# A change to a kernel

A Trainium2 kernel in raw Bass. Each change is traced through the code before it is run; then its result is given, and at the end why.

## The inputs

The reference program's inputs, by name, type and shape:

~~~text
x: float32 [16, 512, 128]
adj: int32 [16, 512, 512]
L0_gnn_Wqkv: float32 [384, 128]
L0_gnn_bqkv: float32 [384]
L0_gnn_Wo: float32 [128, 128]
L0_gnn_bo: float32 [128]
L0_gnn_ln1_g: float32 [128]
L0_gnn_ln1_b: float32 [128]
L0_gnn_W1: float32 [512, 128]
L0_gnn_b1: float32 [512]
L0_gnn_W2: float32 [128, 512]
L0_gnn_b2: float32 [128]
L0_gnn_ln2_g: float32 [128]
L0_gnn_ln2_b: float32 [128]
L1_gnn_adj: float32 [1]
L1_gnn_weight: float32 [4, 128, 128]
L1_gnn_bias: float32 [128]
L2_gnn_W: float32 [128, 128]
L2_gnn_a: float32 [256, 1]
L3_gnn_W: float32 [128, 128]
L3_gnn_b: float32 [128]
L3_gnn_a: float32 [4, 64]
~~~

## The kernel

This version passes the check below. Parts that the changes do not touch are left out, as marked.

~~~python
import numpy as np
import concourse.bass as bass
from concourse import mybir
from contextlib import ExitStack
B, N, D = 16, 512, 128
P = 128
C = N // P
H0, DH = 8, 16
G0 = 2
DFF = 512
F = DFF // P
R = 4
H3, DC = 4, 32
EPS = 1e-5
ALPHA = 0.2
NEG_INF = -9000000000000000.0
NEG_L0 = -1.0e30
BIG = 3.0e38
START = 1
SCALE = float(DH) ** -0.5
WORK = (["q", "k", "v", "ctx0", "ctx1", "ctxT", "wo", "x1T"] + [f"up{f}" for f in range(F)]
        + ["down", "y0T"] + [f"yw{c}" for c in range(C)] + ["rel", "relT", "y1T", "wh", "s2", "pv2", "y2T", "h3",
                                                           "s3", "pv3"])
TILES0 = [(0, h, c) for h in range(H0) for c in range(C)]
TILES2 = [(2, 0, c) for c in range(C)]
TILES3 = [(3, h, c) for h in range(H3) for c in range(C)]
TILES = TILES0 + TILES2 + TILES3
SCORES = TILES0 + [(2, 0)] + [(3, h) for h in range(H3)]
LN = 6
def build(nc, x, xT, adj, adjT, wqT, wkT, wvT, bq, bk, bv, woT, bo, w1T, b1, w2T, b2, ln1g, ln1b, ln2g, ln2b,
          rel_w, rel_b, w2g, w2gT, a2g, w3T, w3, b3c, b3r, a3, out):
    f32, bf16, i32 = mybir.dt.float32, mybir.dt.bfloat16, mybir.dt.int32
    ALU, ACT = mybir.AluOpType, mybir.ActivationFunctionType
    with ExitStack() as ctx:
        def sb(name, shape, dt=f32):
            return ctx.enter_context(nc.sbuf_tensor(name, shape, dt))
        def sem(name):
            return ctx.enter_context(nc.semaphore(name))
        def bank(name, shape=(P, 512)):
            return ctx.enter_context(nc.psum_tensor(name, list(shape), f32))
        wq_s, wk_s = sb("wq_s", [P, P]), sb("wk_s", [P, P])
        bq_s, bk_s = sb("bq_s", [P, 1]), sb("bk_s", [P, 1])
        wv_s, bv_s = sb("wv_s", [P, P]), sb("bv_s", [P, P])
# ... lines 44 to 52 left out
        LOADS = [(wq_s, wqT), (wk_s, wkT), (bq_s, bq), (bk_s, bk), (wv_s, wvT), (bv_s, bv), (wo_s, woT), (bo_s, bo),
                 (w1_s, w1T), (b1_s, b1), (w2_s, w2T), (b2_s, b2), (ln1g_s, ln1g), (ln1b_s, ln1b), (ln2g_s, ln2g),
                 (ln2b_s, ln2b), (relw_s, rel_w), (relb_s, rel_b), (w2g_s, w2g), (w2gT_s, w2gT), (a2_s, a2g),
                 (w3T_s, w3T), (w3_s, w3), (b3c_s, b3c), (b3r_s, b3r), (a3_s, a3)]
        ident = sb("ident", [P, P])
        offdiag = sb("offdiag", [P, C, 512], bf16)
        half_neg = sb("half_neg", [P, C])
        b3w = sb("b3w", [P, P])
        wa_s = sb("wa_s", [P, 2 + 2 * H3])
        wd_s = sb("wd_s", [P, 1 + H3, P])
        c3 = sb("c3", [P, 2 * H3])
        c3s = sb("c3s", [P, H3])
        xT_s, x_s = sb("xT_s", [P, 512]), sb("x_s", [P, C, P])
        adj_s, adjT_s = sb("adj_s", [P, C, 512], i32), sb("adjT_s", [P, C, 512], i32)
        bias0, bias2, bias3 = (sb(f"bias{k}", [P, C, 512], bf16) for k in (0, 2, 3))
        relT = sb("relT", [P, R, C, 512], bf16)
        qT, kT = sb("qT", [P, 512]), sb("kT", [P, 512])
        bqs = sb("bqs", [P, 1])
        head_rows = sb("head_rows", [P, H0])
        V = sb("V", [P, C * H0, 32])
        masked = sb("masked", [P, 2, 512])
        probs = sb("probs", [P, 2, 512])
        probsT_flat = sb("probsT", [P, 2 * 4 * C * 512])
        probsT = probsT_flat.rearrange("p (u h c i) -> p u h c i", u=2, h=4, c=C)
        leaky = sb("leaky", [P, 2, 512])
        aux = sb("aux", [P, 4, 512])
        targets_line = sb("targets_line", [P, 2, 512])
        qh = aux
        targets, line = aux[:, 0:2, :], aux[:, 2:4, :]
        negmax, den, rden = (sb(n, [P, len(TILES)]) for n in ("negmax", "den", "rden"))
        ctx_s = sb("ctx_s", [P, G0, 512])
        rden0 = sb("rden0", [P, G0, C, 4])
        ctxn, ctxnT = sb("ctxn", [P, C, H0, DH]), sb("ctxnT", [P, 512])
        waited = sb("waited", [P, 8])
        t_s, u_s = sb("t_s", [P, C, P]), sb("u_s", [P, C, P])
        stats, mv = sb("stats", [P, C, 6]), sb("mv", [P, C, 2])
        vare, rstd = sb("vare", [P, C]), sb("rstd", [P, C])
        x1, x1T, hT = sb("x1", [P, C, P]), sb("x1T", [P, 512]), sb("hT", [P, F, 512])
        y0T = y1T = y2T = x1T
        x2 = sb("x2", [P, C, P])
        y0 = sb("y0", [P, C, P])
        yrest = leaky
        ysplit = probsT_flat[:, C * 512:C * 512 + C * 3 * R * P // 2].bitcast(bf16)\
            .rearrange("p (c s n) -> p c s n", c=C, s=3)
        adjmax = ysplit[:, :, 0, :]
        relo = pv3_s = ctxnT
        y1 = sb("y1", [P, C, P])
        wh = sb("wh", [P, C, P])
        s_c = sb("s_c", [P, C, 1 + H3])
        y2 = sb("y2", [P, C, P])
        h3 = wh
        y3 = sb("y3", [P, C, P])
        scores = [bank(f"scores_ps{k}") for k in range(2)]
        tr = [bank(f"tr_ps{k}") for k in range(2)]
        acc = bank("acc_ps")
        work = [bank(f"work_ps{k}") for k in range(3)]
        weights_loaded = sem("weights_loaded")
        pool_const, dve_const, prep_ps, prep_sb = (sem(n) for n in ("pool_const", "dve_const", "prep_ps", "prep_sb"))
        xT_loaded, x_loaded, adj_loaded = sem("xT_loaded"), sem("x_loaded"), sem("adj_loaded")
        masks_ready, x_used = sem("masks_ready"), sem("x_used")
        qh_ready = sem("qh_ready")
        work_done = sem("work_done")
        work_out = [sem(f"work_out{k}") for k in range(3)]
        scores_done = sem("scores_done")
        d_copied = sem("d_copied")
        line_done = sem("line_done")
        masked_done = sem("masked_done")
# ... lines 120 to 128 left out
        STARTED = [masks_ready, x_used, *work_out, masked_done, exp_done, turned, probsT_act, probsT_dve, acc_out,
                   ylo, d_copied, y3_free]
        NT, NW = len(TILES), len(WORK)
        def uses(b, name):
            n = WORK.index(name)
            return work_out[n % 3], START + b * len(range(n % 3, NW, 3)) + n // 3
        def out_of(b, name):
            s, n = uses(b, name)
            return s, n + 1
        def before(b, total, n, slots=2):
            return START + b * total + max(n - slots + 1, 0)
        block = ctx.enter_context(nc.Block())
        def flat(t):
            return t.rearrange("p c d -> p (c d)")
        def chunks(t):
            return t.rearrange("p (c d) -> p c d", c=C)
        def each_chunk(row):
            return row[:].unsqueeze(1).broadcast_to([P, C, P])
        @block.sync
        def _(sp):
            for dst, src in LOADS:
                sp.dma_start(dst[:], src).then_inc(weights_loaded, 16)
            with sp.Fori(0, B) as b:
                sp.wait_ge(masks_ready, START + b)
                sp.dma_start(adj_s[:], adj[b].rearrange("(c p) j -> p c j", p=P)).then_inc(adj_loaded, 16)
                sp.dma_start(adjT_s[:], adjT[b].rearrange("(c p) j -> p c j", p=P)).then_inc(adj_loaded, 16)
                sp.wait_ge(x_used, START + b)
                sp.dma_start(xT_s[:], xT[b]).then_inc(xT_loaded, 16)
                sp.dma_start(x_s[:], x[b].rearrange("(c p) d -> p c d", p=P)).then_inc(x_loaded, 16)
            sp.wait_ge(masks_ready, START + B)
            sp.dma_start(adj_s[:], adj[0].rearrange("(c p) j -> p c j", p=P)).then_inc(adj_loaded, 16)
            sp.dma_start(adjT_s[:], adjT[0].rearrange("(c p) j -> p c j", p=P)).then_inc(adj_loaded, 16)
            sp.wait_ge(stored, B * 16)
        @block.gpsimd
        def _(pool):
            for s in STARTED:
                nc.gpsimd.sem_inc(s, START)
            nc.gpsimd.memset(ident[:], 0.0).then_inc(pool_const, 1)
            nc.gpsimd.memset(offdiag[:], NEG_L0).then_inc(pool_const, 1)
            nc.gpsimd.memset(half_neg[:], -0.5).then_inc(pool_const, 1)
            pool.wait_ge(pool_const, 3)
            nc.gpsimd.affine_select(out=ident[:], in_=ident[:], compare_op=ALU.not_equal, fill=1.0, base=0,
                                    pattern=[[-1, P]], channel_multiplier=1).then_inc(pool_const, 1)
            nc.gpsimd.affine_select(out=offdiag[:], in_=offdiag[:], compare_op=ALU.not_equal, fill=0.0, base=0,
                                    pattern=[[P, C], [-1, 512]], channel_multiplier=1).then_inc(pool_const, 1)
            nc.gpsimd.memset(head_rows[:], 1.0).then_inc(pool_const, 1)
            pool.wait_ge(pool_const, 6)
            nc.gpsimd.affine_select(out=head_rows[:], in_=head_rows[:], compare_op=ALU.is_ge, fill=0.0, base=0,
                                    pattern=[[-DH, H0]], channel_multiplier=1).then_inc(pool_const, 1)
            pool.wait_ge(pool_const, 7)
            nc.gpsimd.affine_select(out=head_rows[:], in_=head_rows[:], compare_op=ALU.is_ge, fill=0.0, base=DH - 1,
                                    pattern=[[DH, H0]], channel_multiplier=-1).then_inc(pool_const, 1)
            pool.wait_ge(pool_const, 8)
            def heads(b):
                pool.wait_ge(*out_of(b, "q"))
                for h in range(H0):
                    if h >= 4:
                        pool.wait_ge(scores_done, b * len(SCORES) + C * (h - 3))
                    nc.gpsimd.tensor_tensor(qh[:, h % 4, :], qT[:], head_rows[:, h:h + 1].broadcast_to([P, 512]),
                                            ALU.mult).then_inc(qh_ready, 1)
            def power(b, n):
                pool.wait_ge(ln_var, b * LN + n + 1)
                nc.gpsimd.tensor_tensor(rstd[:], vare[:], half_neg[:], ALU.pow).then_inc(ln_rstd, 1)
            def lines(b, tiles, first, bias):
                pool.wait_ge(masks_ready, START + b + 1)
                for t, (layer, h, c) in enumerate(tiles):
                    n = SCORES.index((layer, h)) - len(TILES0)
                    pool.wait_ge(d_copied, START + b * (1 + H3) + n + 1)
                    pool.wait_ge(masked_done, START + b * NT + first + max(t - 1, 0))
                    nc.gpsimd.tensor_tensor(line[:, t % 2, :], targets_line[:, n % 2, :], bias[:, c, :], ALU.add)\
                        .then_inc(line_done, 1)
            def layers(b):
                for n in range(4):
                    power(b, n)
                lines(b, TILES2, len(TILES0), bias2)
                power(b, 4)
                lines(b, TILES3, len(TILES0) + C, bias3)
                power(b, 5)
            def store(b):
                pool.wait_ge(ln_out, b * LN + LN)
                pool.dma_start(out[b].rearrange("(c p) d -> p c d", p=P), y3[:]).then_inc(stored, 16)
            heads(0)
            with pool.Fori(0, B - 1) as b:
                layers(b)
                store(b)
                heads(b + 1)
                pool.wait_ge(stored, b * 16 + 16)
                nc.gpsimd.sem_inc(y3_free, 1)
            layers(B - 1)
            store(B - 1)
        @block.tensor
        def _(pe):
            pe.wait_ge(weights_loaded, 16 * len(LOADS))
            pe.wait_ge(dve_const, 3)
            pe.wait_ge(pool_const, 5)
            nc.tensor.matmul(work[0][:, 0:2], w2gT_s[:], a2_s[:], start=True, stop=True)
            nc.tensor.matmul(work[0][:, 2:2 + 2 * H3], w3_s[:], a3_s[:], start=True, stop=True)
            nc.tensor.matmul(work[0][:, 16:16 + 2 * H3], b3w[:], a3_s[:], start=True, stop=True).then_inc(prep_ps, 1)
            pe.wait_ge(prep_sb, 1)
            with pe.Fori(0, B) as b:
                def begin(name):
                    pe.wait_ge(*uses(b, name))
                    return work[WORK.index(name) % 3]
                def transposes(name, src):
                    w = begin(name)
                    for c in range(C):
                        ins = nc.tensor.transpose(w[:, c * P:(c + 1) * P], src(c), ident[:])
                    ins.then_inc(work_done, 1)
                def project(name, xt, w_s):
                    w = begin(name)
                    for c in range(C):
                        ins = nc.tensor.matmul(w[:, c * P:(c + 1) * P], xt[:, c * P:(c + 1) * P], w_s,
                                               start=True, stop=True)
                    ins.then_inc(work_done, 1)
                def turn(t):
                    pe.wait_ge(exp_done, START + b * NT + t + 1)
                    pe.wait_ge((probsT_act, probsT_dve)[t % 2], START + b * (NT // 2) + t // 2)
                    for c in range(C):
                        ins = nc.tensor.transpose(tr[t % 2][:, c * P:(c + 1) * P],
                                                  probs[:, t % 2, c * P:(c + 1) * P], ident[:])
                    ins.then_inc(turned, 1)
                def probsT_full(tiles):
                    pe.wait_ge(probsT_act, START + b * (NT // 2) + tiles // 2)
                    pe.wait_ge(probsT_dve, START + b * (NT // 2) + tiles // 2)
                def pv(n, buf, tiles, value):
                    probsT_full(tiles)
                    pe.wait_ge(acc_out, START + b * 3 + n)
                    for c in range(C):
                        for h in range(4):
                            ins = nc.tensor.matmul(acc[32 * h:32 * h + 32, :], value(c, h), probsT[:, buf, h, c, :],
                                                   start=(c == 0), stop=(c == C - 1), tile_position=(0, 32 * h))
                    ins.then_inc(acc_done, 1)
                pe.wait_ge(xT_loaded, b * 16 + 16)
                for name, w_s in (("q", wq_s), ("k", wk_s)):
                    w = begin(name)
                    nc.tensor.matmul(w[:], w_s[:], xT_s[:], start=True, stop=True).then_inc(work_done, 1)
                project("v", xT_s, wv_s[:])
                for name in ("k", "v"):
                    pe.wait_ge(*out_of(b, name))
                n0 = len(TILES0)
                for t in range(n0 + 2):
                    if t < n0:
                        _l, h, c = TILES0[t]
                        if c == 0:
                            pe.wait_ge(qh_ready, b * H0 + h + 1)
                        pe.wait_ge(masked_done, before(b, NT, t))
                        nc.tensor.matmul(scores[t % 2][:], qh[:, h % 4, c * P:(c + 1) * P], kT[:],
                                         start=True, stop=True).then_inc(scores_done, 1)
                    if t >= 2:
                        turn(t - 2)
                    if t == n0 // 2 + 3:
                        pv(0, 0, n0 // 2, lambda c, h: V[:, c * H0 + h, :])
                pv(1, 1, n0, lambda c, h: V[:, c * H0 + 4 + h, :])
                for g in range(G0):
                    pe.wait_ge(acc_out, START + b * 3 + g + 1)
                    transposes(f"ctx{g}", lambda c: ctx_s[:, g, c * P:(c + 1) * P])
                pe.wait_ge(*out_of(b, "ctx0"))
                pe.wait_ge(*out_of(b, "ctx1"))
                transposes("ctxT", lambda c: ctxn[:, c, :, :].rearrange("p h d -> p (h d)"))
                pe.wait_ge(*out_of(b, "ctxT"))
                project("wo", ctxnT, wo_s[:])
                pe.wait_ge(ln_out, b * LN + 1)
                transposes("x1T", lambda c: x1[:, c, :])
                pe.wait_ge(*out_of(b, "x1T"))
                for f in range(F):
                    w = begin(f"up{f}")
                    nc.tensor.matmul(w[:], w1_s[:, f * P:(f + 1) * P], x1T[:], start=True, stop=True)\
                        .then_inc(work_done, 1)
                for f in range(F):
                    pe.wait_ge(*out_of(b, f"up{f}"))
                w = begin("down")
                for c in range(C):
                    for f in range(F):
                        ins = nc.tensor.matmul(w[:, c * P:(c + 1) * P], hT[:, f, c * P:(c + 1) * P], w2_s[:, f, :],
                                               start=(f == 0), stop=(f == F - 1))
                ins.then_inc(work_done, 1)
                pe.wait_ge(ln_out, b * LN + 3)
                transposes("y0T", lambda c: y0[:, c, :])
# ... lines 307 to 328 left out
                def attend(first, tiles, xt, s_name, wh_name, w_s, s_cols):
                    project(wh_name, xt, w_s)
                    w = begin(s_name)
                    k = s_cols.stop - s_cols.start
                    for c in range(C):
                        ins = nc.tensor.matmul(w[:, c * k:c * k + k], xt[:, c * P:(c + 1) * P], wa_s[:, s_cols],
                                               start=True, stop=True)
                    ins.then_inc(work_done, 1)
                    def targets_of(head):
                        n = SCORES.index(tiles[C * head][:2])
                        pe.wait_ge(masked_done, START + b * NT + n0)
                        pe.wait_ge(d_copied, START + b * (1 + H3) + max(n - n0 - 1, 0))
                        nc.tensor.matmul(scores[n % 2][:], wd_s[:, n - n0, :], xt[:], start=True,
                                         stop=True).then_inc(scores_done, 1)
                    targets_of(0)
                    for t in range(len(tiles) + 1):
                        if t % C == 0 and t + C < len(tiles):
                            targets_of(t // C + 1)
                        if t >= 1:
                            turn(first + t - 1)
# ... lines 349 to 355 left out
                for c in range(C):
                    for cj in range(C):
                        ins = nc.tensor.matmul(w[:, c * P:(c + 1) * P], probsT[:, 0, 0, cj, c * P:(c + 1) * P],
                                               wh[:, cj, :], start=(cj == 0), stop=(cj == C - 1))
                ins.then_inc(work_done, 1)
                pe.wait_ge(ln_out, b * LN + 5)
                transposes("y2T", lambda c: y2[:, c, :])
                pe.wait_ge(*out_of(b, "y2T"))
                attend(n0 + C, TILES3, y2T, "s3", "h3", w3T_s[:], slice(2, 2 + H3))
                pe.wait_ge(*out_of(b, "h3"))
                pv(2, 1, NT, lambda c, h: h3[:, c, h * DC:(h + 1) * DC])
                pe.wait_ge(acc_out, START + b * 3 + 3)
                transposes("pv3", lambda c: pv3_s[:, c * P:(c + 1) * P])
        @block.scalar
        def _(act):
            act.wait_ge(weights_loaded, 16 * len(LOADS))
            act.wait_ge(prep_sb, 1)
            with act.Fori(0, B) as b:
                def take(name):
                    n = WORK.index(name)
                    act.wait_ge(work_done, b * NW + n + 1)
                    return work[n % 3], work_out[n % 3]
                def copy(name, dst):
                    w, read = take(name)
                    nc.scalar.activation(dst, w[:], ACT.Copy).then_inc(read, 1)
                def exps(t):
                    act.wait_ge(masked_done, START + b * NT + t + 1)
                    act.wait_ge(turned, before(b, NT, t))
                    nc.scalar.activation(probs[:, t % 2, :], masked[:, t % 2, :], ACT.Exp, bias=negmax[:, t:t + 1],
                                         scale=-1.0, accum_out=den[:, t:t + 1]).then_inc(exp_done, 1)
                def evacuate(t, buf):
                    act.wait_ge(turned, START + b * NT + t + 1)
                    _l, h, c = TILES[t]
                    nc.scalar.activation(probsT[:, buf, h % 4, :, c * P:(c + 1) * P],
                                         tr[t % 2].rearrange("p (c i) -> p c i", c=C), ACT.Copy)\
                        .then_inc(probsT_act, 1)
                def sums(n, dst):
                    act.wait_ge(acc_done, b * 3 + n + 1)
                    nc.scalar.activation(dst, acc[:], ACT.Copy).then_inc(acc_out, 1)
                w, read = take("q")
                nc.scalar.activation(qT[:], w[:], ACT.Identity, bias=bqs[:], scale=SCALE).then_inc(read, 1)
                w, read = take("k")
                nc.scalar.activation(kT[:], w[:], ACT.Identity, bias=bk_s[:]).then_inc(read, 1)
                n0 = len(TILES0)
                for t in range(n0 + 2):
                    if t < n0:
                        exps(t)
                    if t >= 2 and t % 2 == 0:
                        evacuate(t - 2, (t - 2) // 16)
                    if t == n0 // 2 + 5:
                        sums(0, ctx_s[:, 0, :])
                sums(1, ctx_s[:, 1, :])
                copy("ctxT", ctxnT[:])
                copy("x1T", x1T[:])
                for f in range(F):
                    w, read = take(f"up{f}")
                    nc.scalar.activation(hT[:, f, :], w[:], ACT.Relu, bias=b1_s[:, f:f + 1]).then_inc(read, 1)
                copy("y0T", y0T[:])
                for c in range(C + 1):
                    if c < C:
                        act.wait_ge(work_done, b * NW + WORK.index(f"yw{c}") + 1)
                        nc.scalar.activation(ysplit[:, c, 0, :], work[WORK.index(f"yw{c}") % 3][:], ACT.Copy)\
                            .then_inc(yhi, 1)
                    if c >= 1:
                        act.wait_ge(*out_of(b, f"yw{c - 1}"))
                        nc.scalar.activation(ysplit[:, c - 1, 1, :], yrest[:, (c - 1) % 2, :], ACT.Copy)\
                            .then_inc(ymid, 1)
                w, read = take("rel")
                nc.scalar.activation(relo[:], w[:], ACT.Identity, bias=relb_s[:]).then_inc(read, 1)
                def attend(first, tiles, k0, buf):
                    def copy_targets(head):
                        n = SCORES.index(tiles[C * head][:2]) - n0
                        act.wait_ge(scores_done, b * len(SCORES) + n0 + n + 1)
                        act.wait_ge(masked_done, START + b * NT + n0 + C * max(n - 1, 0))
                        nc.scalar.activation(targets[:, n % 2, :], scores[n % 2][:], ACT.Copy)
                        nc.scalar.activation(targets_line[:, n % 2, :], scores[n % 2][:], ACT.Copy,
                                             scale=ALPHA / (1 - ALPHA))\
                            .then_inc(d_copied, 1)
                    copy_targets(0)
                    for t in range(len(tiles) + 1):
                        if t % C == 1 and t + C - 1 < len(tiles):
                            copy_targets(t // C + 1)
                        if t < len(tiles):
                            exps(first + t)
                        if t >= 1 and (t - 1) % 2 == 0:
                            evacuate(first + t - 1, buf)
                copy("y1T", y1T[:])
                copy("wh", wh[:])
                attend(n0, TILES2, 0, 0)
                copy("y2T", y2T[:])
                attend(n0 + C, TILES3, 1, 1)
                sums(2, pv3_s[:])
        @block.vector
        def _(dve):
            nc.vector.memset(V[:], 1.0).then_inc(dve_const, 1)
            dve.wait_ge(weights_loaded, 16 * len(LOADS))
            nc.vector.tensor_scalar(bqs[:], bq_s[:], SCALE, None, ALU.mult).then_inc(dve_const, 1)
            nc.vector.tensor_copy(b3w[:], b3c_s[:].broadcast_to([P, P])).then_inc(dve_const, 1)
            dve.wait_ge(prep_ps, 1)
            nc.vector.tensor_copy(wa_s[:], work[0][:, 0:2 + 2 * H3]).then_inc(dve_const, 1)
            nc.vector.tensor_copy(c3[:], work[0][:, 16:16 + 2 * H3]).then_inc(dve_const, 1)
            dve.wait_ge(dve_const, 5)
            nc.vector.tensor_copy(wd_s[:, 0, :], wa_s[:, 1:2].broadcast_to([P, P])).then_inc(dve_const, 1)
            for h in range(H3):
                k = 2 + H3 + h
                nc.vector.tensor_copy(wd_s[:, 1 + h, :], wa_s[:, k:k + 1].broadcast_to([P, P])).then_inc(dve_const, 1)
            nc.vector.tensor_tensor(c3s[:], c3[:, 0:H3], c3[:, H3:2 * H3], ALU.add).then_inc(prep_sb, 1)
            dve.wait_ge(prep_sb, 1)
            dve.wait_ge(pool_const, 5)
            dve.wait_ge(adj_loaded, 32)
            nc.vector.tensor_tensor(adjmax, adj_s[:], adjT_s[:], ALU.max).then_inc(dve_chain, 1)
            dve.wait_ge(dve_chain, 1)
            nc.vector.scalar_tensor_tensor(bias0[:], adjmax, 0.0, offdiag[:], ALU.is_le, ALU.mult)\
                .then_inc(dve_chain, 1)
            dve.wait_ge(dve_chain, 2)
            with dve.Fori(0, B) as b:
                nc.vector.sem_clear(dve_chain)
                chain = [0]
                def link(ins):
                    chain[0] += 1
                    ins.then_inc(dve_chain, 1)
                def linked():
                    dve.wait_ge(dve_chain, chain[0])
                def take(name):
                    n = WORK.index(name)
                    dve.wait_ge(work_done, b * NW + n + 1)
                    return work[n % 3], work_out[n % 3]
                def layernorm(n, src, dst, gain=None, shift=None):
                    linked()
                    for c in range(C):
                        link(nc.vector.bn_stats(stats[:, c, :], src[:, c, :]))
                    linked()
                    for c in range(C):
                        link(nc.vector.bn_aggr(mv[:, c, :], stats[:, c, :]))
                    linked()
                    nc.vector.tensor_scalar(vare[:], mv[:, :, 1], EPS, None, ALU.add).then_inc(ln_var, 1)
                    dve.wait_ge(ln_rstd, b * LN + n + 1)
                    if gain is None:
                        for c in range(C):
                            ins = nc.vector.tensor_scalar(dst[:, c, :], src[:, c, :], mv[:, c, 0:1], rstd[:, c:c + 1],
                                                          ALU.subtract, ALU.mult)
                            if c < C - 1:
                                link(ins)
                        ins.then_inc(ln_out, 1)
                    else:
                        for c in range(C):
                            link(nc.vector.tensor_scalar(dst[:, c, :], src[:, c, :], mv[:, c, 0:1], rstd[:, c:c + 1],
                                                         ALU.subtract, ALU.mult))
                        linked()
                        link(nc.vector.tensor_tensor(dst[:], dst[:], each_chunk(gain), ALU.mult))
                        linked()
                        nc.vector.tensor_tensor(dst[:], dst[:], each_chunk(shift), ALU.add).then_inc(ln_out, 1)
                w, read = take("v")
                nc.vector.tensor_tensor(V.rearrange("p (c h) k -> p c h k", c=C)[:, :, :, 0:DH],
                                        w.rearrange("p (c h d) -> p c h d", c=C, h=H0),
                                        bv_s.rearrange("p (h d) -> p h d", h=H0).unsqueeze(1)
                                        .broadcast_to([P, C, H0, DH]), ALU.add).then_inc(read, 1)
                linked()
                def mask(t, src, bias, scale=1.0):
                    nc.vector.tensor_tensor_reduce(out=masked[:, t % 2, :], in0=src, in1=bias, scale=-scale, scalar=BIG,
                                                   op0=ALU.add, op1=ALU.min, accum_out=negmax[:, t:t + 1])\
                        .then_inc(masked_done, 1)
                def evacuate(t, buf):
                    dve.wait_ge(turned, START + b * NT + t + 1)
                    _l, h, c = TILES[t]
                    nc.vector.tensor_copy(probsT[:, buf, h % 4, :, c * P:(c + 1) * P],
                                          tr[t % 2].rearrange("p (c i) -> p c i", c=C)).then_inc(probsT_dve, 1)
                def other_mask(k):
                    if k == 0:
                        link(nc.vector.tensor_scalar(bias2[:], adj_s[:], 0.0, NEG_INF, ALU.is_le, ALU.mult))
                    elif k == 1:
                        link(nc.vector.tensor_scalar(bias3[:], adj_s[:], 1.0, NEG_INF, ALU.not_equal, ALU.mult))
                    else:
                        ins = nc.vector.tensor_scalar(relT[:, k - 2, :, :], adjT_s[:], float(k - 1), None,
                                                      ALU.is_equal)
                        if k < 1 + R:
                            link(ins)
                        else:
                            ins.then_inc(masks_ready, 1)
# ... lines 535 to 556 left out
                w, read = take("wo")
                nc.vector.tensor_tensor(flat(u_s), w[:], flat(t_s), ALU.add).then_inc(read, 1)
                dve.wait_ge(*out_of(b, "wo"))
                layernorm(0, u_s, x1, ln1g_s, ln1b_s)
                dve.wait_ge(ln_out, b * LN + 1)
                link(nc.vector.tensor_tensor(t_s[:], x1[:], each_chunk(b2_s), ALU.add))
                linked()
                w, read = take("down")
                nc.vector.tensor_tensor(flat(u_s), w[:], flat(t_s), ALU.add).then_inc(read, 1)
                dve.wait_ge(*out_of(b, "down"))
                layernorm(1, u_s, x2, ln2g_s, ln2b_s)
                dve.wait_ge(ln_out, b * LN + 2)
                nc.vector.tensor_tensor(flat(t_s), flat(x_s), flat(x2), ALU.add).then_inc(x_used, 1)
                dve.wait_ge(x_used, START + b + 1)
                layernorm(2, t_s, y0)
                for c in range(C + 1):
# ... lines 573 to 588 left out
                def attend(first, tiles, k0, buf):
                    for t in range(len(tiles) + 2):
                        if t < len(tiles):
                            _l, h, c = tiles[t]
                            n = SCORES.index(tiles[t][:2]) - n0
                            dve.wait_ge(d_copied, START + b * (1 + H3) + n + 1)
                            dve.wait_ge(exp_done, START + b * NT + first + max(t - 1, 0))
                            dve.wait_ge(line_done, b * len(TILES2 + TILES3) + first - n0 + t + 1)
                            link(nc.vector.tensor_scalar(leaky[:, t % 2, :], targets[:, n % 2, :],
                                                         s_c[:, c, k0 + h:k0 + h + 1], 0.0, ALU.add, ALU.max))
                            linked()
                            mask(first + t, leaky[:, t % 2, :], line[:, t % 2, :], 1 - ALPHA)
                        if t >= 2 and (t - 2) % 2 == 1:
                            evacuate(first + t - 2, buf)
# ... lines 603 to 645 left out
def kernel(**inputs):
# ... lines 647 to 650 left out
    def rows(a):
        return np.broadcast_to(a, (P, a.size))
    a3 = v["L3_gnn_a"]
# ... lines 654 to 670 left out
    }
    nc = bacc.Bacc("TRN2", target_bir_lowering=False, num_devices=1)
    data, args = {}, []
    for name, a in arrays.items():
        data[f"{name}_in"] = np.ascontiguousarray(a)
        args.append(nc.dram_tensor(f"{name}_in", a.shape, mybir.dt.from_np(a.dtype), kind="ExternalInput").ap())
    args.append(nc.dram_tensor("out", v["x"].shape, mybir.dt.float32, kind="ExternalOutput").ap())
    build(nc, *args)
    return run_bass_kernel_spmd(nc, [data], core_ids=[0]).results[0]["out"]
~~~

## The check

Each version is built for the chip and then run in the instruction-level simulator with its race detector on. The run must end, and the outputs must be finite and agree with the reference within bounds. A version can fail by a data race, a semaphore race, a deadlock, NaN or inf, wrong values, a read of memory that it has not written, or a refusal by the build. The simulator fills memory that was never written with NaN and refuses most reads of bytes that still belong to an earlier tile.

## Change 1, to the kernel above

~~~diff
--- before.py
+++ after.py
@@ -18,7 +18,7 @@
 BIG = 3.0e38
 START = 1
 SCALE = float(DH) ** -0.5
-WORK = (["q", "k", "v", "ctx0", "ctx1", "ctxT", "wo", "x1T"] + [f"up{f}" for f in range(F)]
+WORK = (["ctx0", "ctx1", "ctxT", "wo", "q", "k", "v", "x1T"] + [f"up{f}" for f in range(F)]
         + ["down", "y0T"] + [f"yw{c}" for c in range(C)] + ["rel", "relT", "y1T", "wh", "s2", "pv2", "y2T", "h3",
                                                            "s3", "pv3"])
 TILES0 = [(0, h, c) for h in range(H0) for c in range(C)]
@@ -27,8 +27,10 @@
 TILES = TILES0 + TILES2 + TILES3
 SCORES = TILES0 + [(2, 0)] + [(3, h) for h in range(H3)]
 LN = 6
+PRODUCTS = [(0, 0), (0, 1), (1, 0), (1, 1), (0, 2), (2, 0), (1, 2), (2, 1)]
+assert len(PRODUCTS) * DH == P
 def build(nc, x, xT, adj, adjT, wqT, wkT, wvT, bq, bk, bv, woT, bo, w1T, b1, w2T, b2, ln1g, ln1b, ln2g, ln2b,
-          rel_w, rel_b, w2g, w2gT, a2g, w3T, w3, b3c, b3r, a3, out):
+          rel_w, rel_b, w2g, w2gT, a2g, w3T, w3, b3c, b3r, a3, parts_d, out):
     f32, bf16, i32 = mybir.dt.float32, mybir.dt.bfloat16, mybir.dt.int32
     ALU, ACT = mybir.AluOpType, mybir.ActivationFunctionType
     with ExitStack() as ctx:
@@ -56,7 +58,7 @@
                  (w3T_s, w3T), (w3_s, w3), (b3c_s, b3c), (b3r_s, b3r), (a3_s, a3)]
         ident = sb("ident", [P, P])
         offdiag = sb("offdiag", [P, C, 512], bf16)
-        half_neg = sb("half_neg", [P, C])
+        half_neg, one = sb("half_neg", [P, C]), sb("one", [P, 1])
         b3w = sb("b3w", [P, P])
         wa_s = sb("wa_s", [P, 2 + 2 * H3])
         wd_s = sb("wd_s", [P, 1 + H3, P])
@@ -66,9 +68,8 @@
         adj_s, adjT_s = sb("adj_s", [P, C, 512], i32), sb("adjT_s", [P, C, 512], i32)
         bias0, bias2, bias3 = (sb(f"bias{k}", [P, C, 512], bf16) for k in (0, 2, 3))
         relT = sb("relT", [P, R, C, 512], bf16)
-        qT, kT = sb("qT", [P, 512]), sb("kT", [P, 512])
+        stack = sb("stack", [P, 2, H0, 512], bf16)
         bqs = sb("bqs", [P, 1])
-        head_rows = sb("head_rows", [P, H0])
         V = sb("V", [P, C * H0, 32])
         masked = sb("masked", [P, 2, 512])
         probs = sb("probs", [P, 2, 512])
@@ -77,10 +78,12 @@
         leaky = sb("leaky", [P, 2, 512])
         aux = sb("aux", [P, 4, 512])
         targets_line = sb("targets_line", [P, 2, 512])
-        qh = aux
+        qk = targets_line
         targets, line = aux[:, 0:2, :], aux[:, 2:4, :]
+        parts = aux.rearrange("p a i -> p (a i)")[:, 0:3 * 512].bitcast(bf16).rearrange("p (s q i) -> p s q i", s=3, q=2)
+        qk_rest = leaky
         negmax, den, rden = (sb(n, [P, len(TILES)]) for n in ("negmax", "den", "rden"))
-        ctx_s = sb("ctx_s", [P, G0, 512])
+        ctx_s = leaky
         rden0 = sb("rden0", [P, G0, C, 4])
         ctxn, ctxnT = sb("ctxn", [P, C, H0, DH]), sb("ctxnT", [P, 512])
         waited = sb("waited", [P, 8])
@@ -89,17 +92,17 @@
         vare, rstd = sb("vare", [P, C]), sb("rstd", [P, C])
         x1, x1T, hT = sb("x1", [P, C, P]), sb("x1T", [P, 512]), sb("hT", [P, F, 512])
         y0T = y1T = y2T = x1T
-        x2 = sb("x2", [P, C, P])
+        x2 = u_s
         y0 = sb("y0", [P, C, P])
         yrest = leaky
         ysplit = probsT_flat[:, C * 512:C * 512 + C * 3 * R * P // 2].bitcast(bf16)\
             .rearrange("p (c s n) -> p c s n", c=C, s=3)
         adjmax = ysplit[:, :, 0, :]
         relo = pv3_s = ctxnT
-        y1 = sb("y1", [P, C, P])
+        y1 = x1
         wh = sb("wh", [P, C, P])
         s_c = sb("s_c", [P, C, 1 + H3])
-        y2 = sb("y2", [P, C, P])
+        y2 = y0
         h3 = wh
         y3 = sb("y3", [P, C, P])
         scores = [bank(f"scores_ps{k}") for k in range(2)]
@@ -110,7 +113,9 @@
         pool_const, dve_const, prep_ps, prep_sb = (sem(n) for n in ("pool_const", "dve_const", "prep_ps", "prep_sb"))
         xT_loaded, x_loaded, adj_loaded = sem("xT_loaded"), sem("x_loaded"), sem("adj_loaded")
         masks_ready, x_used = sem("masks_ready"), sem("x_used")
-        qh_ready = sem("qh_ready")
+        first_ps, first_sb = sem("first_ps"), sem("first_sb")
+        split_step = sem("split_step")
+        parts_stored, stack_loaded = sem("parts_stored"), sem("stack_loaded")
         work_done = sem("work_done")
         work_out = [sem(f"work_out{k}") for k in range(3)]
         scores_done = sem("scores_done")
@@ -148,16 +153,35 @@
         def _(sp):
             for dst, src in LOADS:
                 sp.dma_start(dst[:], src).then_inc(weights_loaded, 16)
-            with sp.Fori(0, B) as b:
-                sp.wait_ge(masks_ready, START + b)
+            def load_adj(b):
                 sp.dma_start(adj_s[:], adj[b].rearrange("(c p) j -> p c j", p=P)).then_inc(adj_loaded, 16)
                 sp.dma_start(adjT_s[:], adjT[b].rearrange("(c p) j -> p c j", p=P)).then_inc(adj_loaded, 16)
-                sp.wait_ge(x_used, START + b)
-                sp.dma_start(xT_s[:], xT[b]).then_inc(xT_loaded, 16)
+            def load_x(b):
                 sp.dma_start(x_s[:], x[b].rearrange("(c p) d -> p c d", p=P)).then_inc(x_loaded, 16)
-            sp.wait_ge(masks_ready, START + B)
-            sp.dma_start(adj_s[:], adj[0].rearrange("(c p) j -> p c j", p=P)).then_inc(adj_loaded, 16)
-            sp.dma_start(adjT_s[:], adjT[0].rearrange("(c p) j -> p c j", p=P)).then_inc(adj_loaded, 16)
+            def stack_parts(b):
+                sp.wait_ge(split_step, b * 4 + 4)
+                sp.dma_start(parts_d, parts[:]).then_inc(parts_stored, 16)
+                sp.wait_ge(parts_stored, b * 16 + 16)
+                for k, pair in enumerate(PRODUCTS):
+                    for side, part in enumerate(pair):
+                        sp.dma_start(stack[k * DH:(k + 1) * DH, side, :, :],
+                                     parts_d[:, part, side, :].rearrange("(h d) i -> d h i", d=DH))\
+                            .then_inc(stack_loaded, 16)
+            def ahead(b, following):
+                sp.wait_ge(masks_ready, START + b + 1)
+                load_adj(following)
+                sp.dma_start(xT_s[:], xT[following]).then_inc(xT_loaded, 16)
+                stack_parts(b + 1)
+            sp.dma_start(xT_s[:], xT[0]).then_inc(xT_loaded, 16)
+            load_adj(0)
+            load_x(0)
+            stack_parts(0)
+            with sp.Fori(0, B - 1) as b:
+                ahead(b, b + 1)
+                sp.wait_ge(x_used, START + b + 1)
+                load_x(b + 1)
+            ahead(B - 1, 0)
+            sp.wait_ge(stack_loaded, (B + 1) * 16 * 2 * len(PRODUCTS))
             sp.wait_ge(stored, B * 16)
         @block.gpsimd
         def _(pool):
@@ -171,21 +195,17 @@
                                     pattern=[[-1, P]], channel_multiplier=1).then_inc(pool_const, 1)
             nc.gpsimd.affine_select(out=offdiag[:], in_=offdiag[:], compare_op=ALU.not_equal, fill=0.0, base=0,
                                     pattern=[[P, C], [-1, 512]], channel_multiplier=1).then_inc(pool_const, 1)
-            nc.gpsimd.memset(head_rows[:], 1.0).then_inc(pool_const, 1)
+            nc.gpsimd.memset(one[:], 1.0).then_inc(pool_const, 1)
             pool.wait_ge(pool_const, 6)
-            nc.gpsimd.affine_select(out=head_rows[:], in_=head_rows[:], compare_op=ALU.is_ge, fill=0.0, base=0,
-                                    pattern=[[-DH, H0]], channel_multiplier=1).then_inc(pool_const, 1)
-            pool.wait_ge(pool_const, 7)
-            nc.gpsimd.affine_select(out=head_rows[:], in_=head_rows[:], compare_op=ALU.is_ge, fill=0.0, base=DH - 1,
-                                    pattern=[[DH, H0]], channel_multiplier=-1).then_inc(pool_const, 1)
-            pool.wait_ge(pool_const, 8)
-            def heads(b):
-                pool.wait_ge(*out_of(b, "q"))
-                for h in range(H0):
-                    if h >= 4:
-                        pool.wait_ge(scores_done, b * len(SCORES) + C * (h - 3))
-                    nc.gpsimd.tensor_tensor(qh[:, h % 4, :], qT[:], head_rows[:, h:h + 1].broadcast_to([P, 512]),
-                                            ALU.mult).then_inc(qh_ready, 1)
+            ones = one[:].unsqueeze(1).broadcast_to([P, 2, 512])
+            def split(b):
+                nc.gpsimd.tensor_tensor(parts[:, 0], qk[:], ones, ALU.mult).then_inc(split_step, 1)
+                pool.wait_ge(split_step, b * 4 + 1)
+                nc.gpsimd.tensor_tensor(qk_rest[:], qk[:], parts[:, 0], ALU.subtract).then_inc(split_step, 1)
+                pool.wait_ge(split_step, b * 4 + 2)
+                nc.gpsimd.tensor_tensor(parts[:, 1], qk_rest[:], ones, ALU.mult).then_inc(split_step, 1)
+                pool.wait_ge(split_step, b * 4 + 3)
+                nc.gpsimd.tensor_tensor(parts[:, 2], qk_rest[:], parts[:, 1], ALU.subtract).then_inc(split_step, 1)
             def power(b, n):
                 pool.wait_ge(ln_var, b * LN + n + 1)
                 nc.gpsimd.tensor_tensor(rstd[:], vare[:], half_neg[:], ALU.pow).then_inc(ln_rstd, 1)
@@ -198,7 +218,11 @@
                     nc.gpsimd.tensor_tensor(line[:, t % 2, :], targets_line[:, n % 2, :], bias[:, c, :], ALU.add)\
                         .then_inc(line_done, 1)
             def layers(b):
-                for n in range(4):
+                power(b, 0)
+                for name in ("q", "k"):
+                    pool.wait_ge(*out_of(b, name))
+                split(b + 1)
+                for n in range(1, 4):
                     power(b, n)
                 lines(b, TILES2, len(TILES0), bias2)
                 power(b, 4)
@@ -207,11 +231,11 @@
             def store(b):
                 pool.wait_ge(ln_out, b * LN + LN)
                 pool.dma_start(out[b].rearrange("(c p) d -> p c d", p=P), y3[:]).then_inc(stored, 16)
-            heads(0)
+            pool.wait_ge(first_sb, 2)
+            split(0)
             with pool.Fori(0, B - 1) as b:
                 layers(b)
                 store(b)
-                heads(b + 1)
                 pool.wait_ge(stored, b * 16 + 16)
                 nc.gpsimd.sem_inc(y3_free, 1)
             layers(B - 1)
@@ -225,6 +249,14 @@
             nc.tensor.matmul(work[0][:, 2:2 + 2 * H3], w3_s[:], a3_s[:], start=True, stop=True)
             nc.tensor.matmul(work[0][:, 16:16 + 2 * H3], b3w[:], a3_s[:], start=True, stop=True).then_inc(prep_ps, 1)
             pe.wait_ge(prep_sb, 1)
+            pe.wait_ge(xT_loaded, 16)
+            for w, w_s in zip(scores, (wq_s, wk_s)):
+                nc.tensor.matmul(w[:], w_s[:], xT_s[:], start=True, stop=True).then_inc(first_ps, 1)
+            for c in range(C):
+                ins = nc.tensor.matmul(tr[0][:, c * P:(c + 1) * P], xT_s[:, c * P:(c + 1) * P], wv_s[:],
+                                       start=True, stop=True)
+            ins.then_inc(first_ps, 1)
+            pe.wait_ge(first_sb, 3)
             with pe.Fori(0, B) as b:
                 def begin(name):
                     pe.wait_ge(*uses(b, name))
@@ -258,21 +290,13 @@
                             ins = nc.tensor.matmul(acc[32 * h:32 * h + 32, :], value(c, h), probsT[:, buf, h, c, :],
                                                    start=(c == 0), stop=(c == C - 1), tile_position=(0, 32 * h))
                     ins.then_inc(acc_done, 1)
-                pe.wait_ge(xT_loaded, b * 16 + 16)
-                for name, w_s in (("q", wq_s), ("k", wk_s)):
-                    w = begin(name)
-                    nc.tensor.matmul(w[:], w_s[:], xT_s[:], start=True, stop=True).then_inc(work_done, 1)
-                project("v", xT_s, wv_s[:])
-                for name in ("k", "v"):
-                    pe.wait_ge(*out_of(b, name))
+                pe.wait_ge(stack_loaded, b * 32 * len(PRODUCTS) + 32 * len(PRODUCTS))
                 n0 = len(TILES0)
                 for t in range(n0 + 2):
                     if t < n0:
                         _l, h, c = TILES0[t]
-                        if c == 0:
-                            pe.wait_ge(qh_ready, b * H0 + h + 1)
                         pe.wait_ge(masked_done, before(b, NT, t))
-                        nc.tensor.matmul(scores[t % 2][:], qh[:, h % 4, c * P:(c + 1) * P], kT[:],
+                        nc.tensor.matmul(scores[t % 2][:], stack[:, 0, h, c * P:(c + 1) * P], stack[:, 1, h, :],
                                          start=True, stop=True).then_inc(scores_done, 1)
                     if t >= 2:
                         turn(t - 2)
@@ -287,6 +311,11 @@
                 transposes("ctxT", lambda c: ctxn[:, c, :, :].rearrange("p h d -> p (h d)"))
                 pe.wait_ge(*out_of(b, "ctxT"))
                 project("wo", ctxnT, wo_s[:])
+                pe.wait_ge(xT_loaded, b * 16 + 32)
+                for name, w_s in (("q", wq_s), ("k", wk_s)):
+                    w = begin(name)
+                    nc.tensor.matmul(w[:], w_s[:], xT_s[:], start=True, stop=True).then_inc(work_done, 1)
+                project("v", xT_s, wv_s[:])
                 pe.wait_ge(ln_out, b * LN + 1)
                 transposes("x1T", lambda c: x1[:, c, :])
                 pe.wait_ge(*out_of(b, "x1T"))
@@ -370,6 +399,13 @@
         def _(act):
             act.wait_ge(weights_loaded, 16 * len(LOADS))
             act.wait_ge(prep_sb, 1)
+            def q_out(bank, read):
+                nc.scalar.activation(qk[:, 0, :], bank[:], ACT.Identity, bias=bqs[:], scale=SCALE).then_inc(read, 1)
+            def k_out(bank, read):
+                nc.scalar.activation(qk[:, 1, :], bank[:], ACT.Identity, bias=bk_s[:]).then_inc(read, 1)
+            act.wait_ge(first_ps, 2)
+            q_out(scores[0], first_sb)
+            k_out(scores[1], first_sb)
             with act.Fori(0, B) as b:
                 def take(name):
                     n = WORK.index(name)
@@ -392,10 +428,6 @@
                 def sums(n, dst):
                     act.wait_ge(acc_done, b * 3 + n + 1)
                     nc.scalar.activation(dst, acc[:], ACT.Copy).then_inc(acc_out, 1)
-                w, read = take("q")
-                nc.scalar.activation(qT[:], w[:], ACT.Identity, bias=bqs[:], scale=SCALE).then_inc(read, 1)
-                w, read = take("k")
-                nc.scalar.activation(kT[:], w[:], ACT.Identity, bias=bk_s[:]).then_inc(read, 1)
                 n0 = len(TILES0)
                 for t in range(n0 + 2):
                     if t < n0:
@@ -406,6 +438,8 @@
                         sums(0, ctx_s[:, 0, :])
                 sums(1, ctx_s[:, 1, :])
                 copy("ctxT", ctxnT[:])
+                q_out(*take("q"))
+                k_out(*take("k"))
                 copy("x1T", x1T[:])
                 for f in range(F):
                     w, read = take(f"up{f}")
@@ -441,6 +475,7 @@
                             evacuate(first + t - 1, buf)
                 copy("y1T", y1T[:])
                 copy("wh", wh[:])
+                act.wait_ge(parts_stored, b * 16 + 32)
                 attend(n0, TILES2, 0, 0)
                 copy("y2T", y2T[:])
                 attend(n0 + C, TILES3, 1, 1)
@@ -462,6 +497,13 @@
             nc.vector.tensor_tensor(c3s[:], c3[:, 0:H3], c3[:, H3:2 * H3], ALU.add).then_inc(prep_sb, 1)
             dve.wait_ge(prep_sb, 1)
             dve.wait_ge(pool_const, 5)
+            def v_out(bank, read):
+                nc.vector.tensor_tensor(V.rearrange("p (c h) k -> p c h k", c=C)[:, :, :, 0:DH],
+                                        bank.rearrange("p (c h d) -> p c h d", c=C, h=H0),
+                                        bv_s.rearrange("p (h d) -> p h d", h=H0).unsqueeze(1)
+                                        .broadcast_to([P, C, H0, DH]), ALU.add).then_inc(read, 1)
+            dve.wait_ge(first_ps, 3)
+            v_out(tr[0], first_sb)
             dve.wait_ge(adj_loaded, 32)
             nc.vector.tensor_tensor(adjmax, adj_s[:], adjT_s[:], ALU.max).then_inc(dve_chain, 1)
             dve.wait_ge(dve_chain, 1)
@@ -505,12 +547,6 @@
                         link(nc.vector.tensor_tensor(dst[:], dst[:], each_chunk(gain), ALU.mult))
                         linked()
                         nc.vector.tensor_tensor(dst[:], dst[:], each_chunk(shift), ALU.add).then_inc(ln_out, 1)
-                w, read = take("v")
-                nc.vector.tensor_tensor(V.rearrange("p (c h) k -> p c h k", c=C)[:, :, :, 0:DH],
-                                        w.rearrange("p (c h d) -> p c h d", c=C, h=H0),
-                                        bv_s.rearrange("p (h d) -> p h d", h=H0).unsqueeze(1)
-                                        .broadcast_to([P, C, H0, DH]), ALU.add).then_inc(read, 1)
-                linked()
                 def mask(t, src, bias, scale=1.0):
                     nc.vector.tensor_tensor_reduce(out=masked[:, t % 2, :], in0=src, in1=bias, scale=-scale, scalar=BIG,
                                                    op0=ALU.add, op1=ALU.min, accum_out=negmax[:, t:t + 1])\
@@ -560,6 +596,7 @@
                 layernorm(0, u_s, x1, ln1g_s, ln1b_s)
                 dve.wait_ge(ln_out, b * LN + 1)
                 link(nc.vector.tensor_tensor(t_s[:], x1[:], each_chunk(b2_s), ALU.add))
+                v_out(*take("v"))
                 linked()
                 w, read = take("down")
                 nc.vector.tensor_tensor(flat(u_s), w[:], flat(t_s), ALU.add).then_inc(read, 1)
@@ -674,6 +711,7 @@
     for name, a in arrays.items():
         data[f"{name}_in"] = np.ascontiguousarray(a)
         args.append(nc.dram_tensor(f"{name}_in", a.shape, mybir.dt.from_np(a.dtype), kind="ExternalInput").ap())
+    args.append(nc.dram_tensor("parts", (P, 3, 2, N), mybir.dt.bfloat16, kind="Internal").ap())
     args.append(nc.dram_tensor("out", v["x"].shape, mybir.dt.float32, kind="ExternalOutput").ap())
     build(nc, *args)
     return run_bass_kernel_spmd(nc, [data], core_ids=[0]).results[0]["out"]
~~~

### Trace

1. The diff, in order.
   - `WORK` now begins ctx0, ctx1, ctxT, wo, q, k, v, x1T. The length is unchanged.
   - `PRODUCTS` has eight pairs and 8*16 = 128. A `parts_d` argument is added.
   - `one` is added, and `stack` [P,2,8,512] bf16 replaces `qT`, `kT`, `head_rows`.
   - New aliases: `qk = targets_line`, `parts` on aux floats 0..1535, `qk_rest = ctx_s = leaky`, `x2 = u_s`, `y1 = x1`, `y2 = y0`.
   - New semaphores: `first_ps`, `first_sb`, `split_step`, `parts_stored`, `stack_loaded`.
   - SP: prologue loads, `stack_parts`, `ahead`.
   - Pool: `split` replaces `heads`; `layers` calls `split(b + 1)`.
   - PE: prologue q, k, v into scores[0], scores[1], tr[0]; scores from `stack`; q, k, v moved after wo.
   - ACT: `q_out`, `k_out` twice; a wait on `parts_stored`.
   - DVE: `v_out` in the prologue and after layernorm 0.
   - The host adds the Internal DRAM tensor.

2. New work indices: ctx0 0, ctx1 1, ctxT 2, wo 3, q 4, k 5, v 6, x1T 7. Bank 0 holds 0, 3, 6; bank 1 holds 1, 4, 7; bank 2 holds 2, 5. For b=0, `begin("q")` waits work_out[1] >= 2 (ctx1 read), `begin("k")` work_out[2] >= 2 (ctxT read), and `begin("v")` work_out[0] >= 3 (wo read). PE issues them in list order, so `take` counts match. Each bank's readers are serialised by `begin`, so ACT and DVE increments on one `work_out` keep their order.

3. Can q, k, v deadlock the loop? ACT takes q and k after ctxT. DVE takes wo, runs layernorm 0, and needs `power(b, 0)`, which Pool issues before waiting for q and k. v is then taken, and x1T needs only `ln_out` and q's evacuation. `split(b + 1)` therefore completes. No cycle appears.

4. V loses its explicit PE wait. The next reader is `pv(0)` of trip b+1. In trip b, up1 is index 9 and waits work_out[0] >= START + 3 within the trip, which includes v. Prologue v is covered by `pe.wait_ge(first_sb, 3)`, the full total. V's old readers are PE's pv matmuls, issued before v; the Trainium skill states that matmuls complete in program order. This closes.

5. `stack`: `stack_parts` waits split_step 4 for b=0, stores, waits parts_stored 16, then issues 16 DMAs, 256 in all. PE waits 256 at b=0, 2048 at b=7 and 4096 at b=15, always the full total of every DMA issued. The batch for b+1 is held by split_step 4(b+2), behind q and k of trip b, which follow all layer-0 scores. The final total is 17*256 = 4352. Each waited value is the full one, as the Trainium skill requires for DMA. Both matmul operands are bf16.

6. `parts` overlaps targets (floats 0..1023) and half of line (1024..1535). Could ACT's targets overwrite them before the store? `act.wait_ge(parts_stored, b * 16 + 32)` precedes attend, and Pool's lines wait for `d_copied`, which follows it. Closed. `split(b + 1)` writes after `power(b, 0)`, whose `ln_var` follows trip b-1's masks on DVE.

7. `leaky`: ctx_s is read by the PE transposes ctx0 and ctx1, before q. qk_rest is written only after q and k are out. yrest comes after layernorm 2, whose `ln_rstd` comes from Pool instructions after split. Each Q7 core finishes its share in order and the increment needs all eight, so this closes. The middle split steps wait on `split_step` 1, 2, 3, all from Pool.

8. xT_s: `ahead(b)` reloads after masks_ready START+b+1. DVE reaches those increments after v_out of the prologue (b=0) or of trip b-1, so its matmul readers are done. PE waits 32 at b=0, the full count of two loads. adj counts remain 32 per load, with 17 loads. How the omitted lines wait on them is not printed.

9. `x2 = u_s` is normalised in place chunk by chunk; statistics are taken first. `y1 = x1` and `y2 = y0` reuse tensors transposed much earlier; some uses fall in omitted lines. SBUF changes by 16384 + 4 - 4096 - 4096 - 6144 - 32 = 2020 B per partition; the total cannot be formed.

10. Prologue semaphores. PE increments `first_ps` three times: q, k, v. ACT waits 2; one engine completes these in order, so value 2 means q and k. DVE waits 3, the total.

11. `first_sb` has three increments: `q_out(scores[0], first_sb)` and `k_out(scores[1], first_sb)` on ACT, and `v_out(tr[0], first_sb)` on DVE. Pool runs `pool.wait_ge(first_sb, 2)` then `split(0)`, which reads `qk[:]`, both halves. Is v_out held until k_out has finished? DVE's waits before it are prep_sb 1, pool_const 5 and first_ps 3. None is raised by ACT. ACT's waits are weights_loaded, prep_sb 1 and first_ps 2; none is raised by v_out.

12. Value 2 can be q+k, or q+v while k_out is still running. In the second case Pool's first multiply reads `qk[:, 1, :]` while ACT writes it. ACT takes two 512-column activations back to back after first_ps 2, while DVE needs four short matmuls more and one add, so the q+v order is plausible. PE's wait for 3 comes on another engine and does not restrain Pool. Even if k arrives first in one run, nothing fixes which increments meet the 2.

13. Is a partial count across engines closed by an earlier Pool wait? The only Pool waits before it are pool_const 3 and pool_const 6, all from Pool. It stays open.

14. Weighing: the moved work order, stack, V and aliases close where printed. The fault is `pool.wait_ge(first_sb, 2)`, met in the prologue before any trip. The ambiguous count exists on every schedule; the overlap on `qk[:, 1, :]` follows from it and depends on timing. The forecast is a semaphore race, with a data race on qk as the neighbouring label.

Verdict before the run: it fails with a semaphore race (chance of passing: 6 in 100).

### Result

The version failed with a semaphore race.

~~~text
SemaphoreRace: DVE (I-1917) increments semaphore 111:first_sb from 2 to 3 and is not ordered after Pool (I-205)'s wait for it >= 2, which can be met by Activation (I-1434) (incremented it to 1), Activation (I-1435) (incremented it to 2) and also by Activation (I-1434) (incremented it to 1) and this update: on hardware the wait may pass after either.
~~~

## Trying a fix

Steps 11 and 12 found this. Activation I-1434 and I-1435 are q_out and k_out, DVE I-1917 is v_out, and Pool I-205 is the wait before split(0). Its count of 2 must become 3, the only value that always includes k_out.

~~~diff
--- before.py
+++ after.py
@@ -232,5 +232,5 @@
                 pool.wait_ge(ln_out, b * LN + LN)
                 pool.dma_start(out[b].rearrange("(c p) d -> p c d", p=P), y3[:]).then_inc(stored, 16)
-            pool.wait_ge(first_sb, 2)
+            pool.wait_ge(first_sb, 3)
             split(0)
             with pool.Fori(0, B - 1) as b:
~~~

At 3 the wait counts all increments of first_sb, so both halves of qk are written before split(0), in any order. No cycle arises: v_out needs first_ps 3 and constants that Pool has already issued, and PE waits for the same total. The first_ps wait for 2 counts increments of PE alone, in order. What remains is a second fault in the loop, perhaps an alias whose uses are left out, which the early stop hid. Chance of passing: 80 in 100.

The patched version passed the check.

The run confirms the patch, which was not run on a chip. It cures the fault, at the price of some order: `split(0)` now also waits for V, which it does not read. "must become 3" is too strong: `v_out` on a semaphore of its own, with PE waiting for both, would leave Pool's 2 sound. "v_out needs first_ps 3 and constants" omits `weights_loaded`, `prep_ps` and `prep_sb`. The pass shows no hidden second fault.

## Why change 1 failed

The rule is the one that the message applies: an increment that a wait for at least a count does not count must be ordered after that wait or after the increments that it counts, unless it cannot meet the wait in place of one of them. `v_out` was ordered after neither. Before the change, q, k and v raised different `work_out` semaphores, and `begin` held each bank's next user until the last read.

A chip could be harmed. The Trainium skill's architecture overview says that the engines run in parallel and synchronise only through semaphores. With q and v counted first, the k parts stacked for the first batch could be wrong. That order was not run.

The trace in hindsight. The forecast was right, and by the real cause. Steps 11 and 12 decided it, and both conclusions hold. Recounted: 256 per stack batch, 4352 in all, 2020 B of growth, `work_out` thresholds 2, 2 and 3 for q, k and v. Step 11's list of DVE's waits before `v_out` is incomplete: DVE also waits for `weights_loaded`, `prep_ps` 1 and `dve_const` 5. ACT raises none of these either, so its conclusion stands. Step 13 holds too: no earlier Pool wait closes the count. Step 3 says too little: PE reaches q, k, v and then x1T only behind its wait for `xT_loaded`, which SP's `ahead` ties to `masks_ready`; the calls that raise `masks_ready` are in left-out lines. Steps 3, 8 and 9 leaned in part on left-out lines. The patched version leaves the code of steps 2 to 9 unchanged, so its pass shows no fault there that the check catches.

To carry over. When a change lets two engines raise one semaphore, compare every wait on it with the total: a smaller wait is safe only if no increment it does not count can meet it in place of one it counts, as when each is ordered after it, or after the increments it counts.
